# A change to a kernel

A Trainium2 kernel in raw Bass. Each change is traced through the code before it is run; then its result is given, and at the end why.

## The inputs

The reference program's inputs, by name, type and shape:

~~~text
L0_attn_x: float32 [4, 1024, 256]
L0_attn_w_qkv: float32 [768, 256]
L0_attn_w_proj: float32 [256, 256]
L0_attn_b_proj: float32 [256]
L0_attn_q_gamma: float32 [16]
L0_attn_q_beta: float32 [16]
L0_attn_k_gamma: float32 [16]
L0_attn_k_beta: float32 [16]
L0_ffn_w_gate: int32 [768, 256]
L0_ffn_w_up: int32 [768, 256]
L0_ffn_w_down: int32 [256, 768]
L1_attn_w_qkv: float32 [256, 768]
L1_attn_w_out: float32 [256, 256]
L1_attn_head_scales: float32 [8]
L1_ffn_norm_weight: float32 [256]
L1_ffn_router_weight: float32 [16, 256]
L1_ffn_router_bias: float32 [16]
L1_ffn_fc1_weight: float32 [12, 1024, 256]
L1_ffn_fc1_bias: float32 [12, 1024]
L1_ffn_fc2_weight: float32 [12, 256, 1024]
L1_ffn_fc2_bias: float32 [12, 256]
L1_ffn_constant_vectors: float32 [2, 256]
~~~

## The kernel

This version passes the check below. Parts that the changes do not touch are left out, as marked.

~~~python
from contextlib import ExitStack
import numpy as np
import concourse.bass as bass
from concourse import mybir
F32 = mybir.dt.float32
BF16 = mybir.dt.bfloat16
I32 = mybir.dt.int32
U32 = mybir.dt.uint32
ALU = mybir.AluOpType
ACT = mybir.ActivationFunctionType
AX = mybir.AxisListType
P = 128
BATCH, SEQ, DIM = 4, 1024, 256
TOKENS = BATCH * SEQ
TILES = TOKENS // P
TPB = SEQ // P
CD = DIM // P
BLK = 512
TPK = BLK // P
BLOCKS = TOKENS // BLK
# ... lines 21 to 23 left out
E, CAP = 16, 512
SLOT_COLS = 256 + 4
H0, D0 = 16, 16
G0 = 4
HG0 = H0 // G0
QK0_EPS = 1e-6
VS0 = 32
QK_COLS = 2 * H0 * D0
# ... lines 32 to 38 left out
C_IDENT, C_MASK_Q, C_MASK_K, C_BEFORE, C_COS, C_SIN, C_IOTA, C_DIRS, C_NAMES, C_SPARE = np.cumsum(
# ... lines 40 to 48 left out
    half = D0 // 2
# ... lines 50 to 53 left out
    for at, table in ((C_COS, cos), (C_SIN, sin)):
# ... lines 55 to 63 left out
class Alloc:
# ... lines 65 to 73 left out
    def sem(self, name):
        self.sems.append(self.nc.alloc_semaphore(f"{self.phase}_{name}"))
# ... lines 76 to 81 left out
        self.nc, self.phase, self.end = nc, phase, nc.sbuf_usable_end // 32 * 32
# ... lines 83 to 85 left out
def phase_qkv0(nc, d, keep, stacks, shared):
    with ExitStack() as ctx:
        a = Alloc(nc, ctx, "a")
        const = keep["const"]
        ident = const[:, C_IDENT:C_IDENT + P]
# ... lines 91 to 111 left out
        QK = [a.ps(f"QK{i}", [P, QK_COLS]) for i in range(2)]
        V = a.ps("V", [P, DIM])
        YT = [a.ps(f"YT{i}", [P, QK_BLK, P]) for i in range(2)]
# ... lines 115 to 125 left out
        yt_ready, hi_done, lo_done = (a.sem(n) for n in ("yt_ready", "hi_done", "lo_done"))
# ... lines 127 to 133 left out
        def _(sp):
# ... lines 135 to 140 left out
            def store(b, h, pieces=1):
                for k in range(pieces):
                    sp.wait_ge(lo_done, b * TPB + h * TPK + (k + 1) * TPK // pieces)
# ... lines 144 to 172 left out
        def _(pool):
# ... lines 174 to 195 left out
        def _(pe):
            pe.wait_ge(centred, 1)
            def qk(b, t):
# ... lines 199 to 204 left out
                for c in range(CD):
                    mm = pe.matmul(QK[t % 2][:], xT[:, h, c, at:at + P], wT[:, c, 0:QK_COLS],
                                   start=(c == 0), stop=(c == CD - 1))
                mm.then_inc(qk_ready, 1)
            def values(b, t):
                n = b * TPB + t
                h, at = t // TPK, (t % TPK) * P
                if not (first(b) and t < 1):
                    pe.wait_ge(v_done, n)
                for c in range(CD):
                    mm = pe.matmul(V[:], xT[:, h, c, at:at + P], wT[:, c, QK_COLS:3 * DIM],
                                   start=(c == 0), stop=(c == CD - 1))
                mm.then_inc(v_ready, 1)
            def turn(b, t):
                n = b * TPB + t
                pe.wait_ge(y_done, n + 1)
                if not (first(b) and t < 2):
                    pe.wait_ge(lo_done, n - 1)
                for i in range(QK_BLK):
                    mm = pe.matmul(YT[t % 2][:, i], y[:, t % 4, i * P:(i + 1) * P], ident, is_transpose=True,
                                   start=(i == 0), stop=(i == QK_BLK - 1), skip_group_check=True)
                mm.then_inc(yt_ready, 1)
# ... lines 227 to 248 left out
        def _(act):
            for h in range(2):
                act.sem_inc(parts_out[h], 16)
# ... lines 252 to 254 left out
            act.activation(neg[:], ident, ACT.Copy, scale=-1.0).then_inc(neg_set, 1)
            act.wait_ge(vaug_set, 1)
            def steps(b, lo, hi):
                for k in range(lo, hi):
# ... lines 259 to 267 left out
                    if old:
# ... lines 269 to 271 left out
                        act.activation(at[:, 0], YT[t % 2][:], ACT.Copy).then_inc(hi_done, 1)
                        act.wait_ge(turned_low, n - 2)
                        act.activation(at[:, 1], YT[t % 2][:], ACT.Copy).then_inc(lo_done, 1)
                    if k < TPB:
# ... lines 276 to 281 left out
                        act.activation(vaug[:, k % 4, :, 0:D0], V[:].rearrange("p (h c) -> p h c", h=H0),
                                       ACT.Copy).then_inc(v_done, 1)
# ... lines 284 to 290 left out
        def _(dve):
# ... lines 292 to 379 left out
        self.outT = nc.alloc_sbuf_tensor_at("x_outT", [P, SEQ // BLK, BLK], F32, offset=top - 4 * 1024)
# ... lines 381 to 415 left out
class Stacks0:
# ... lines 417 to 422 left out
    def add(self, a, buffers):
        for i in buffers:
            self.q.append(self.shared.q0 if i == 0 else a.sb(f"qst{i}", [P, PAIRS0, SEQ], F32R))
            self.k.append(self.shared.k0 if i == 0 else a.sb(f"kst{i}", [P, PAIRS0, SEQ], F32R))
            self.v.append(self.shared.v0[i] if i < 2 else a.sb(f"vst{i}", [P, TPB, G0, VS0]))
            self.qk_in.append(a.sem(f"q_in{i}"))
            self.v_in.append(a.sem(f"v_in{i}"))
    def load(self, sp, d, b, hg, what="qkv"):
# ... lines 431 to 439 left out
        if "v" in what:
            src = d["v0"][tok, hg * G0 * VS0:(hg + 1) * G0 * VS0].rearrange("(t p) c -> p t c", p=P)
            sp.dma_start(self.v[hg][:].rearrange("p t j c -> p t (j c)"), src).then_inc(self.v_in[hg], 16)
def phase_attention0(nc, d, keep, weights, stacks, shared):
    HALVES = SEQ // BLK
    ROUNDS = HALVES * TPB
    UNITS = ROUNDS * G0
    TPH = TPB // HALVES
    HALF_STEPS = PAIRS0 * TPH * R0
    ORDER = [0, 2, 1, 3]
    STEPS = HALVES * HALF_STEPS
    GROUPS = BATCH * HG0
# ... lines 452 to 457 stand in the diff
    K = len(PAIRS1) * D0
    KM = K + HALVES1
    BUFS = HG0
    MROWS = R0 * PAIRS0 * HALVES1 * TPH
    ROW_DMAS = 16 * R0 * PAIRS0
    ONES_DMAS = 16 * BUFS * R0
    ZERO_ROWS = 4
    def place(s):
        return s + sum(s >= first for first in TURN_UNITS)
    def bank(s):
        return place(s) % SBANKS
# ... lines 469 to 475 stand in the diff
        return g == GROUPS - 1 and s >= WIDE_FROM
    def head_of(g, s):
        return s % G0 if g == GROUPS - 1 and s // G0 > WIDE_FROM // G0 else ORDER[s % G0]
    def exps_before(at):
        return sum(place(s) < at for s in range(UNITS)) - sum(place(s) - LAPS >= at for s in range(UNITS))
    def step_at(x):
        return x // HALF_STEPS, x // (R0 * PAIRS0) % TPH, x // R0 % PAIRS0, R0 - 1 - x % R0
    with ExitStack() as ctx:
        a = Alloc(nc, ctx, "b", stacks.alloc)
        stacks.add(a, range(stacks.EARLY, BUFS))
        qst, kst, vst, q_in, v_in = stacks.q, stacks.k, stacks.v, stacks.qk_in, stacks.v_in
        ident = keep["const"][:, C_IDENT:C_IDENT + P]
        probs = a.sb("probs", [P, RING, BLK])
        outT = shared.outT
        maxima = a.sb("maxima", [P, HALVES, R0 * PAIRS0, TPH])
        mhalves = a.sb("mhalves", [P, P // MROWS, R0 * PAIRS0, HALVES1, TPH])
        mrows = a.sb("mrows", [HALVES * MROWS, P])
        ones = a.sb("ones", [HALVES1, 1, SEQ])
        zero = a.sb("zero", [P, ZERO_ROWS * SLOT_COLS])
        PM = [a.ps(f"PM{i}", [P, HALVES, BLK]) for i in range(MTILES)]
        PS = [a.ps(f"PS{i}", [P, BLK]) for i in range(SBANKS)]
        PO = a.ps("PO", [P, BLK])
        PT = PS[TURN_PLACES[0] % SBANKS][:, 0:P]
        WIDE = [*(tile[:, kh] for tile in PM for kh in range(HALVES)),
                *(PS[b][:] for b in (bank(WIDE_FROM - 2), bank(WIDE_FROM - 1), TURN_PLACES[0] % SBANKS))]
        def score_bank(g, s):
            return WIDE[(s - WIDE_FROM) % WBANKS] if wide(g, s) else PS[bank(s)][:]
# ... lines 503 to 506 left out
        scores, exped, pv_done, out_copied = (a.sem(n) for n in ("scores", "exped", "pv_done", "out_copied"))
        out_stored = [a.sem(f"out_stored{i}") for i in range(HALVES)]
        zeroed, zero_out = a.sem("zeroed"), a.sem("zero_out")
        FIRST_TOKENS, MORE_TOKENS = slice(0, SEQ), slice(SEQ, (BATCH - 1) * SEQ)
# ... lines 511 to 518 left out
        def _(sp):
            def rows(u):
                g, half = u // HALVES, u % HALVES
                sp.wait_ge(m_copied, u + 1)
                for r in range(R0):
                    for p in range(PAIRS0):
                        at, first_row = r * ROWS0 + K, half * MROWS + (r * PAIRS0 + p) * HALVES1 * TPH
                        sp.dma_start(qst[g % BUFS][at:at + HALVES1, p, half * BLK:(half + 1) * BLK].bitcast(F32),
# ... lines 527 to 533 stand in the diff
            sp.wait_ge(shared.qkv_stored, shared.QKV_DMAS)
            stacks.load(sp, d, 0, 1)
            rows(0)
            for g in range(GROUPS):
                if g > 0:
                    store(g - 1, 1)
                rows(HALVES * g + 1)
# ... lines 541 to 551 stand in the diff
                store(g, 0)
                if g + 1 < GROUPS:
                    rows(HALVES * (g + 1))
                if g == 0:
                    stacks.load(sp, d, 0, 3)
                if g == HG0:
                    for half in range(HALVES):
# ... lines 559 to 563 left out
                if g == GROUPS - 3:
                    sp.wait_ge(zero_out, 16 * ZERO_DMAS)
                    for half in range(HALVES):
# ... lines 567 to 572 left out
            for half in range(HALVES):
# ... lines 574 to 576 left out
        def _(pool):
# ... lines 578 to 581 left out
            for i in range(BUFS):
# ... lines 583 to 587 left out
            def cut_maxima(u):
                half = u % HALVES
# ... lines 590 to 598 left out
            for u in range(TURNS):
# ... lines 600 to 619 left out
                if u == TURNS - 2:
                    pool.wait_ge(shared.bproj_in, 16)
                    for n in range(2):
                        pool.wait_ge(shared.xin_in[n], 16)
                        pool.tensor_tensor(shared.xin[:, n], shared.xin[:, n],
                                           shared.bproj[:].unsqueeze(1).to_broadcast([P, TPK, DIM]), ALU.add)\
                            .then_inc(shared.biased, 1)
            assert (TURNS - FIRST_BLANKS) * BLANKS >= ZERO_DMAS
            pool.wait_ge(zero_out, 16 * ZERO_DMAS)
# ... lines 629 to 635 stand in the diff
                n, buf, first = g * STEPS + x, g % BUFS, half * BLK + t * P
                at = slice(r * ROWS0, r * ROWS0 + K)
                if kh == 0:
                    pe.wait_ge(max_taken, n + 1)
                mm = pe.matmul(PM[n % MTILES][:, kh], qst[buf][at, p, first:first + P],
                               kst[buf][at, p, kh * BLK:(kh + 1) * BLK], start=True, stop=True)
                if kh == HALVES - 1:
                    mm.then_inc(max_scores, 1)
            def max_products(g, x):
                if x == 0:
                    pe.wait_ge(q_in[g % BUFS], (g // BUFS + 1) * turns)
                for kh in range(HALVES):
                    max_product(g, x, kh)
# ... lines 649 to 664 stand in the diff
                if s == 0:
                    pe.wait_ge(v_in[g % BUFS], (g // BUFS + 1) * 16)
                if s % (UNITS // HALVES) == 0:
                    pe.wait_ge(rows_in, (HALVES * g + half + 1) * ROW_DMAS)
                p, r = head_of(g, s) // R0, head_of(g, s) % R0
                free, w = place(s) - SBANKS, s - WIDE_FROM
                if wide(g, s):
                    if w < MTILES * HALVES:
                        pe.wait_ge(max_taken, MTILES + TURNS * HALF_STEPS)
                    elif w == WBANKS - 1:
                        pe.wait_ge(m_copied, TURNS)
                    else:
                        pe.wait_ge(exped, g * UNITS + s - WBANKS + (w < WBANKS) + 1 + SBANKS)
                elif free == TURN_PLACES[0]:
                    pe.wait_ge(m_copied, HALVES * g + 2)
                elif free == TURN_PLACES[1] and g + 1 < GROUPS:
                    pe.wait_ge(m_copied, HALVES * g + 3)
                else:
                    pe.wait_ge(exped, g * UNITS + exps_before(free + 1) + SBANKS)
                at = slice(r * ROWS0, r * ROWS0 + KM)
                pe.matmul(score_bank(g, s), kst[g % BUFS][at, p, kt * P:(kt + 1) * P],
                          qst[g % BUFS][at, p, half * BLK:(half + 1) * BLK], start=True, stop=True).then_inc(scores, 1)
                x = AHEAD + s // HALVES
                ahead, x = g + x // STEPS, x % STEPS
                if ahead < GROUPS:
# ... lines 690 to 707 stand in the diff
            for x in range(HALF_STEPS + LEAD, AHEAD):
                max_products(0, x)
# ... lines 710 to 727 stand in the diff
                mine = slice(u % HALVES * MROWS, (u % HALVES + 1) * MROWS)
                act.wait_ge(m_turned, u + 1)
# ... lines 730 to 743 stand in the diff
                for s in range(UNITS):
# ... lines 745 to 755 stand in the diff
            def take(n):
                half, t, p, r = step_at(n % STEPS)
                if n % HALF_STEPS == 0 and n // HALF_STEPS >= HALVES:
                    dve.wait_ge(m_cut, n // HALF_STEPS - 1)
                dve.wait_ge(max_scores, n + 1)
                dve.tensor_reduce(maxima[:, half, r * PAIRS0 + p, t:t + 1], PM[n % MTILES][:].rearrange("p h n -> p (h n)"),
                                  AX.X, ALU.max).then_inc(max_taken, 1)
            for n in range(TURNS * HALF_STEPS):
# ... lines 764 to 787 left out
HPS = SEQ // BLK
def lagged(b, h, lag):
    m = h - lag
    if m >= HPS or (first(b) and m < 0):
        return None
    return b * HPS + m, m % 2, first(b)
# ... lines 794 to 867 left out
def phase_ffn0(nc, d, keep, weights, shared):
    with ExitStack() as ctx:
        a = Alloc(nc, ctx, "c", weights.alloc)
        const = keep["const"]
        ident = const[:, C_IDENT:C_IDENT + P]
# ... lines 873 to 876 left out
        LATE_TOKENS = slice((BATCH - 1) * SEQ, TOKENS)
# ... lines 878 to 881 left out
        x1 = a.sb("x1", [P, 2, TPK, DIM])
        x1T = a.sb("x1T", [P, HALVES1, CD, BLK], F32R)
# ... lines 884 to 895 left out
        TR = [a.ps(f"TR{i}", [P, BLK]) for i in range(2)]
        PG = [a.ps(f"PG{i}", [P, BLK]) for i in range(2)]
        PU = [a.ps(f"PU{i}", [P, BLK]) for i in range(2)]
        PO = [a.ps(f"PO{i}", [P, BLK]) for i in range(2)]
        QK = [PG[0], PG[1], PU[0], PU[1]]
        prep, vset = a.sem("prep"), a.sem("vset")
        seen = a.sem("seen")
        names = ("weighed", "att2_high", "att2_low", "projected", "summed1",
                 "stat1", "aggr1", "std1", "rstd1", "x1_done", "x1_turned", "x1_high", "x1_low", "gated", "upped", "silu", "hidden", "h_high", "h_low",
                 "downed", "summed2", "stat2", "aggr2", "std2", "rstd2", "x2_done", "x2_turned", "x2_high", "x2_low",
                 "qk_ready", "hi_done", "lo_done", "v_ready", "v_copied")
        S = {n: a.sem(n) for n in names}
        x2_out = [a.sem(f"x2_out{i}") for i in range(2)]
        halves_out = a.sem("halves_out")
# ... lines 910 to 915 stand in the diff
            def step(b, h):
                if now := lagged(b, h, 0):
                    n, i, new = now
                    if n == 0:
                        sp.wait_ge(shared.last_stored, 16)
                        sp.dma_start(totals[:], shared.totals_of(d, LATE_TOKENS)).then_inc(totals_in, 16)
# ... lines 922 to 924 left out
                    if n == BLOCKS - HPS:
                        sp.wait_ge(shares_out, 16)
                    if not new:
# ... lines 928 to 931 left out
                if (b, h) == (BATCH - 1, HPS):
# ... lines 933 to 935 left out
                    sp.wait_ge(S["weighed"], BLOCKS)
                    load_keys1(sp, d, 0, shared.q1, shared.k1, shared.q1_in)
                    sp.wait_ge(S["summed1"], BLOCKS * TPK)
                    load_values1(sp, d, 0, shared.v1[0], shared.v1_in)
                if now := lagged(b, h, 2):
                    n, i, new = now
                    tok = slice(n * BLK, (n + 1) * BLK)
                    sp.wait_ge(S["x2_done"], (n + 1) * TPK)
                    sp.dma_start(d["x2"][tok, :].rearrange("(p t) c -> p (t c)", p=P), x2[:, i].rearrange("p t c -> p (t c)"))\
                      .then_inc(x2_out[i] if n < BLOCKS - 1 else shared.ffn_stored, 16)
            block_pipeline(sp, step, LAG)
            for k in range(4):
                sp.wait_ge(S["lo_done"], BLOCKS * 4 + k + 1)
# ... lines 949 to 953 left out
            sp.wait_ge(halves_out, 16 * BLOCKS)
        @block.gpsimd
        def _(pool):
# ... lines 957 to 964 left out
            def step(b, h):
                if (now := lagged(b, h, 0)) and not now[2]:
                    n, i, new = now
# ... lines 968 to 970 left out
                if now := lagged(b, h, 1):
                    n, i, new = now
# ... lines 973 to 978 left out
        def _(pe):
            def turn(out, src, count):
                for c in range(CD):
                    for t in range(TPK):
                        mm = pe.transpose(out[c][:, t * P:(t + 1) * P], src[:, t, c * P:(c + 1) * P], ident)
                    mm.then_inc(count, 1)
            def product(out, lhs, rhs, chunks):
                for k, (left, right) in enumerate(PAIRS1):
                    for c in range(chunks):
                        mm = pe.matmul(out, lhs(left, c), rhs(right, c), start=(k == 0 and c == 0),
                                       stop=(k == len(PAIRS1) - 1 and c == chunks - 1))
                return mm
# ... lines 991 to 996 stand in the diff
                    turn(TR, x2[:, i], S["x2_turned"])
            def turn_x1(b, h):
                if now := lagged(b, h, 0):
                    n, i, new = now
                    pe.wait_ge(S["x1_done"], (n + 1) * TPK)
                    if lagged(b, h, 2):
                        pe.wait_ge(S["lo_done"], n * 4)
                    turn(PG, x1[:, i], S["x1_turned"])
            def step(b, h):
                now = lagged(b, h, 1)
                if now:
                    n, i, new = now
                    pe.wait_ge(S["x1_low"], (n + 1) * CD)
                    if not (new and i == 0):
                        pe.wait_ge(S["lo_done"], n * 4)
                for k in range(HC):
                    if k == 3:
                        turn_x2(b, h)
                    if now:
                        if not (new and i == 0 and k < 2):
                            pe.wait_ge(S["hidden"], n * HC + k - 1)
                        for w, out, done in ((wgate, PG, "gated"), (wup, PU, "upped")):
                            product(out[k % 2][:], lambda s, c: w[:, s, c, k * P:(k + 1) * P], lambda s, c: x1T[:, s, c, :],
                                    CD).then_inc(S[done], 1)
                if now := lagged(b, h, 0):
                    n, i, new = now
                    pe.wait_ge(S["att2_low"], (n + 1) * CD)
                    for t in range(TPK):
# ... lines 1025 to 1028 left out
                        product(PO[t % 2][:, 0:DIM], lambda s, c: att2T[:, s, c, t * P:(t + 1) * P],
                                lambda s, c: wproj[:, s, c, :], CD).then_inc(S["projected"], 1)
                if now := lagged(b, h, 2):
                    n, i, new = now
                    pe.wait_ge(S["x2_low"], (n + 1) * CD)
                    pe.wait_ge(S["hidden"], (n + 2) * HC if lagged(b, h, 1) else BLOCKS * HC)
# ... lines 1035 to 1049 left out
                for t in range(TPK):
                    if t == TPK // 2:
                        turn_x1(b, h)
                    if now:
                        n, i, new = now
# ... lines 1055 to 1065 left out
        def _(act):
            for i in range(2):
                act.sem_inc(v_out[i], 16)
            act.sem_inc(halves_out, 16)
            act.wait_ge(prep, 1)
            act.activation(warm[:], eps[:], ACT.Sqrt)
            def deviation(which, i, n, count, done):
                act.wait_ge(S[count], (n + 1) * TPK)
                act.activation(std[:, which], moments[:, which, :, 1], ACT.Sqrt, bias=eps[:, 0:1]).then_inc(S[done], 1)
            def high_halves(n, xT, banks, name):
                for c in range(CD):
                    act.wait_ge(S[name + "_turned"], n * CD + c + 1)
                    act.activation(xT[:, 0, c], banks[c][:], ACT.Copy).then_inc(S[name + "_high"], 1)
            def step(b, h):
                gated = lagged(b, h, 1)
                for k in range(HC):
                    if k == 3 and (now := lagged(b, h, 2)):
                        high_halves(now[0], x2T, TR, "x2")
                    if k == 2 and (now := lagged(b, h, 0)) and now[0] > 0:
                        n, i, new = now
                        act.wait_ge(S["weighed"], n + 1)
                        act.wait_ge(S["projected"], n * TPK)
                        for c in range(CD):
                            act.activation(att2T[:, 0, c], att[:, c], ACT.Copy).then_inc(S["att2_high"], 1)
                    if gated:
                        n, i, new = gated
                        act.wait_ge(S["gated"], n * HC + k + 1)
                        if not (new and i == 0 and k < 2):
                            act.wait_ge(S["hidden"], n * HC + k - 1)
                        act.activation(gate[:, k % 2], PG[k % 2][:], ACT.Silu).then_inc(S["silu"], 1)
                if now := lagged(b, h, 2):
                    n, i, new = now
                    act.wait_ge(v_out[i], stored(b, h, 2))
                    if n == 0:
                        act.wait_ge(prep, PREP)
                    for t in range(TPK):
                        act.wait_ge(S["v_ready"], n * TPK + t + 1)
                        act.activation(vaug[:, i, :, t, :, 0:D1],
                                       PO[t % 2][:, 0:DIM].rearrange("p (g j c) -> p g j c", g=HG1, j=G1),
                                       ACT.Copy).then_inc(S["v_copied"], 1)
# ... lines 1106 to 1115 stand in the diff
                    act.wait_ge(S["v_copied"], (n + 1) * TPK)
                    act.dma_start(values1(d, n // HPS)[:, :, i].rearrange("g p c -> p g c"),
                                  vaug[:, i].rearrange("p g t j c -> p g (t j c)"))\
                       .then_inc(v_out[i] if n < BLOCKS - 1 else shared.ffn_stored, 16)
                    if n < BLOCKS - 1:
# ... lines 1121 to 1126 stand in the diff
            for i in range(2):
                dve.sem_inc(x2_out[i], 16)
            dve.sem_inc(S["lo_done"], 4)
            dve.sem_inc(S["weighed"], 1)
            dve.sem_inc(S["att2_high"], CD)
            dve.sem_inc(S["att2_low"], CD)
            def moments_of(which, src, n, count, done):
# ... lines 1134 to 1137 left out
                dve.sem_inc(seen, 1)
# ... lines 1139 to 1152 left out
            def weigh(b, h):
                if (now := lagged(b, h, 0)) and now[0] > 0:
                    n, i, new = now
# ... lines 1156 to 1160 left out
            def step(b, h):
                gated = lagged(b, h, 1)
                for k in range(HC):
                    if k == 0:
                        weigh(b, h)
                    if k == 3 and (now := lagged(b, h, 2)):
# ... lines 1167 to 1169 left out
                    if gated:
                        n, i, new = gated
# ... lines 1172 to 1178 left out
                if now := lagged(b, h, 0):
                    n, i, new = now
                    dve.wait_ge(shared.biased, n + 1)
                    for t in range(TPK):
                        dve.wait_ge(S["projected"], n * TPK + t + 1)
                        dve.tensor_tensor(s1[:, t], xin[:, i, t], PO[t % 2][:, 0:DIM], ALU.add).then_inc(S["summed1"], 1)
                    moments_of(0, s1[:], n, "summed1", "1")
                if now := lagged(b, h, 2):
                    n, i, new = now
                    dve.wait_ge(halves_out, n * 16 + 16)
                    for k in range(4):
# ... lines 1190 to 1192 left out
                        dve.tensor_tensor(halves[:, 1, k], QK[k][:], halves[:, 0, k], ALU.subtract)\
                           .then_inc(S["lo_done"], 1)
                if now := lagged(b, h, 0):
                    n, i, new = now
                    norm(0, s1[:], x1[:, i], n, "1", "x1_done")
                now = lagged(b, h, 1)
                for t in range(TPK):
                    if t == TPK // 2 and (other := lagged(b, h, 0)):
                        low_halves(other[0], x1T, [bank[:] for bank in PG], "x1")
                    if now:
                        n, i, new = now
                        dve.wait_ge(S["downed"], n * TPK + t + 1)
                        dve.tensor_tensor(s2[:, t], x1[:, i, t], PO[t % 2][:, 0:DIM], ALU.add).then_inc(S["summed2"], 1)
                if now:
                    moments_of(1, s2[:], now[0], "summed2", "2")
                if now := lagged(b, h, 1):
                    n, i, new = now
# ... lines 1210 to 1232 left out
class Routed:
    def __init__(self, nc, ctx, shared):
# ... lines 1235 to 1237 left out
        self.sums_in = [a.sem(f"sums_in{n}") for n in range(BLOCKS)]
# ... lines 1239 to 1244 left out
class Routing:
    UNITS = [(0, TPB), (TPB, TPB), (2 * TPB, TPB), (3 * TPB, TPK), (3 * TPB + TPK, TPK)]
    ORIGINS = [48, 96, 144, 185]
    STEPS = 20
# ... lines 1249 to 1256 left out
    SEND_COPY = 24
# ... lines 1258 to 1260 left out
    SCATTER = 47
    BEHIND = SCATTER - SEND_COPY
# ... lines 1263 to 1285 left out
        self.before = a.sb("before", [P, P], BF16)
# ... lines 1287 to 1332 left out
        first, count = cls.UNITS[u]
# ... lines 1334 to 1384 left out
    def send_sums(self, sp, outT, g, half):
# ... lines 1386 to 1388 left out
        for j in range(G1):
            rows = slice(j * P // G1, (j + 1) * P // G1)
            sp.dma_start(self.totals[rows, half], outT[j * VS1 + D1:j * VS1 + D1 + 1, half]).then_inc(self.totals_in[half], 16)
# ... lines 1392 to 1421 left out
    def wait_shares_free(self, sp, b):
        sp.wait_ge(self.logits_ready, self.parts_through(b if b + 1 < BATCH else len(self.UNITS) - 1))
# ... lines 1424 to 1426 left out
    def multiply(self, pe, ident, spare, u, k):
# ... lines 1428 to 1430 left out
        if n is not None:
# ... lines 1432 to 1437 left out
            for t in range(TPK):
                for c in range(CD):
                    mm = pe.matmul(out[:, t // 2, t % 2 * DIM:(t % 2 + 1) * DIM],
                                   self.sums[b % 2][:, n % HPS, c, t * P:(t + 1) * P],
                                   self.wout[:, c, :], start=(c == 0), stop=(c == CD - 1))
            mm.then_inc(self.projected, 1)
        n = self.block_at(u, k, self.TURN)
        if n is not None:
# ... lines 1446 to 1449 left out
            for c in range(CD):
                for t in range(TPK):
                    mm = pe.transpose(out[:, c, t * P:(t + 1) * P], self.tokens.x3[:, n * TPK + t, c * P:(c + 1) * P], ident)
            mm.then_inc(self.x3_turned, 1)
        if part := self.part_at(u, k):
# ... lines 1455 to 1460 left out
            for t in part[1]:
                i, at = (start + t) // TPK % HPS, (start + t) % TPK * P
                for c in range(CD):
                    mm = pe.matmul(out[:, 0, t * E:(t + 1) * E], self.x3T[b % 2][:, i, c, at:at + P],
                                   self.wrn[:, c, :], start=(c == 0), stop=(c == CD - 1))
            mm.then_inc(self.logits_ready, 1)
# ... lines 1467 to 1502 left out
    def choose(self, dve, u, k):
# ... lines 1504 to 1520 left out
        for i, first in enumerate(self.STATS[:len(self.blocks(u))]):
# ... lines 1522 to 1535 left out
        if n is not None:
            dve.wait_ge(self.stat, (n + 1) * TPK)
            dve.sem_inc(self.seen, 1)
# ... lines 1539 to 1585 left out
        if k == self.EXPS + 1:
# ... lines 1587 to 1593 left out
            dve.sem_inc(self.seen, 1)
        for tile in self.tiles_at(u, k, self.CHOICE + 5):
            t = tile % TPB
            best = dve.max(self.best[:, t], self.prob[:, t])
            if tile == start + count - 1:
                best.then_inc(step, 1)
                past(7)
                dve.sem_inc(self.seen, 1)
# ... lines 1602 to 1673 left out
    def send(self, pool, d, u, k):
        start, count = self.UNITS[u]
        if self.SCATTER <= k < self.SCATTER + count * TOP_K:
            t, c = (start + (k - self.SCATTER) // TOP_K) % TPB, (k - self.SCATTER) % TOP_K
            if k == self.SCATTER:
                pool.wait_ge(self.routed, u + 1)
                pool.wait_ge(self.xn_done, start + count)
                pool.sem_inc(self.pool_seen, 1)
# ... lines 1682 to 1703 left out
def experts(nc, ctx, d, keep, weights, tokens, shared, banks):
    ST = CAP // P
    PLAIN = E_MLP - E_COPY
    TR, PH, PY = banks
    WARM = (50, 8)
    a, over = Alloc(nc, ctx, "f", shared.alloc), Overlay(nc, "f")
    ident = keep["const"][:, C_IDENT:C_IDENT + P]
# ... lines 1711 to 1769 left out
    def sync(sp):
# ... lines 1771 to 1802 left out
        sp.wait_ge(out_done, 16 * BLOCKS)
        sp.wait_ge(last_out, 16 * ST)
    def tensor(pe):
        def turn(s, i):
            n = s * 2 + i
            pe.wait_ge(x_in[i], (s + 1) * 16)
            for c in range(CD):
                if not is_first(s, i):
                    pe.wait_ge(x_low, (n - 1) * CD + c + 1)
                for t in range(ST):
                    mm = pe.transpose(TR[c][:, t * P:(t + 1) * P], x[:, i, t, c * P:(c + 1) * P], ident)
                mm.then_inc(turned, 1)
        def up(s, i):
# ... lines 1816 to 1818 left out
            for f in range(FC):
# ... lines 1820 to 1822 left out
                for k, (w, half) in enumerate(((w1_high, 0), (w1_high, 1), (w1_low, 0))):
                    for c in range(CD):
                        mm = pe.matmul(PH[f % 4][:], w[:, c, at], xT[:, half, c, :], start=(k == 0 and c == 0),
                                       stop=(k == 2 and c == CD - 1))
                mm.then_inc(h_ready, 1)
        def down(n, i, new):
            pe.wait_ge(w2_done, n + 1)
            for t in range(ST):
# ... lines 1831 to 1833 left out
                for f in range(FC):
                    if t == 0:
                        pe.wait_ge(h_left, n * FC + f + 1)
                    for k, (hidden, w) in enumerate(((h_high, w2_high), (h_low, w2_high), (h_high, w2_low))):
                        mm = pe.matmul(PY[t % 2][:], hidden[:, f, at], w[:, i, f, :], start=(f == 0 and k == 0),
                                       stop=(f == FC - 1 and k == 2))
                mm.then_inc(y_ready, 1)
# ... lines 1841 to 1855 left out
    def scalar(act):
# ... lines 1857 to 1864 left out
        def scale(n, i):
            for t in range(ST):
                act.wait_ge(y_done, n * ST + t + 1)
                act.activation(y[:, i, t], y[:, i, t], ACT.Copy, scale=coef[:, i, t:t + 1]).then_inc(y_scaled, 1)
                if isinstance(n, int) and n == 0:
                    scale_plain(t)
        def body(s, i):
            n = s * 2 + i
            for c in range(CD):
                act.wait_ge(turned, n * CD + c + 1)
                act.activation(xT[:, 0, c], TR[c][:], ACT.Copy).then_inc(x_high, 1)
# ... lines 1876 to 1904 left out
    def gpsimd(pool):
        pool.sem_inc(y_free, 2)
# ... lines 1907 to 1916 left out
        pool.wait_ge(tokens.x3_out, 16 * (BLOCKS - HPS))
        pool.wait_ge(tokens.last_x3_out, 16 * HPS)
        for n in range(LAST):
# ... lines 1920 to 1925 left out
            for t in range(ST):
                pool.wait_ge(y_scaled, n * ST + t + 1)
                pool.sem_inc(pool_seen, 1)
                add(y[:, i, t], to[:, i, t:t + 1])
            pool.wait_ge(sent, 16 * (n + 1) * (ST + 1) + (16 if n > 0 else -16))
            pool.sem_inc(y_free, 1)
# ... lines 1932 to 1949 left out
        pool.wait_ge(out_done, 16 * BLOCKS)
        for t in range(ST):
            pool.wait_ge(last_normed, t + 1)
            pool.sem_inc(pool_seen, 1)
# ... lines 1954 to 2073 left out
def phase_layer1(nc, d, keep, weights, tokens, shared):
    K = len(PAIRS1) * D1
    KM = K + HALVES1
    BUFS = HG1
    GROUPS = BATCH * HG1
    RING = 8
    SBANKS, MTILES = 3, 2
    STEP_LIST = [(qt, kh) for qt in range(TPB) for kh in range(qt // TPK + 1)]
    ROUND_LIST = [(half, kt) for half in range(HPS) for kt in range((half + 1) * TPK)]
    STEPS, ROUNDS = len(STEP_LIST), len(ROUND_LIST)
    UNITS = ROUNDS * G1
# ... lines 2085 to 2120 left out
    with ExitStack() as ctx:
        a = Alloc(nc, ctx, "d", shared.alloc)
        const = keep["const"]
        ident = const[:, C_IDENT:C_IDENT + P]
        qst = [shared.q1] + [a.sb(f"qst{i}", [P, G1, SEQ], F32R) for i in range(1, BUFS)]
        kst = [shared.k1] + [a.sb(f"kst{i}", [P, G1, SEQ], F32R) for i in range(1, BUFS)]
        vst = shared.v1 + [a.sb(f"vst{i}", [P, TPB, G1, VS1]) for i in range(2, BUFS)]
        probs = a.sb("probs", [P, RING, BLK])
        outT = a.sb("outT", [P, HPS, BLK])
# ... lines 2130 to 2135 left out
        PM = [a.ps(f"PM{i}", [P, G1, BLK]) for i in range(MTILES)]
        PS = [a.ps(f"PS{i}", [P, BLK]) for i in range(SBANKS)]
        PO = a.ps("PO", [P, BLK])
        PT = PS[TURN_PLACE % SBANKS][:, 0:P]
        setup, ones_set = a.sem("setup"), a.sem("ones_set")
        q_in = [shared.q1_in] + [a.sem(f"q_in{i}") for i in range(1, BUFS)]
# ... lines 2142 to 2146 left out
        scores, exped, masked, pv_done, out_copied = (
# ... lines 2148 to 2159 left out
        def _(sp):
# ... lines 2161 to 2212 left out
        def _(pe):
            pe.sem_inc(pv_done, RING // G1)
            pe.wait_ge(setup, 2)
            def max_product(g, t, j):
# ... lines 2217 to 2222 left out
                mm = pe.matmul(PM[n % MTILES][:, j, 0:w], qst[g % BUFS][0:K, j, qt * P:(qt + 1) * P],
                               kst[g % BUFS][0:K, j, kh * BLK:kh * BLK + w], start=True, stop=not diagonal)
                if j == G1 - 1:
                    if diagonal:
                        for i in range(G1):
                            mm = pe.matmul(PM[n % MTILES][:, i, w - P:w], identb, mask_q, start=False, stop=True)
# ... lines 2229 to 2232 left out
            def values(g, r):
                half, kt = ROUND_LIST[r]
                q0, w = queries(half, kt)
                if r == 0:
                    pe.wait_ge(v_in[g % BUFS], (g // BUFS + 1) * 16)
                if DIAGONAL[r]:
                    pe.wait_ge(masked, g * MASKS + masks_through(r))
                else:
                    pe.wait_ge(exped, g * UNITS + (r + 1) * G1 + SBANKS)
                if kt == 0:
                    pe.wait_ge(out_copied, g * HPS + half + 1)
                for j in range(G1):
                    mm = pe.matmul(PO[j * VS1:(j + 1) * VS1, q0 - half * BLK:q0 - half * BLK + w],
                                   vst[g % BUFS][:, kt, j, :], probs[:, (r * G1 + j) % RING, 0:w], start=(kt == 0),
                                   stop=(kt == (half + 1) * TPK - 1), tile_position=(0, j * VS1))
                mm.then_inc(pv_done, 1)
            def slot(g, i):
                left = groups_left(g)
                half, kt = ROUND_LIST[i]
# ... lines 2252 to 2297 left out
        def _(pool):
# ... lines 2299 to 2327 left out
        def _(act):
# ... lines 2329 to 2333 left out
            def copy_out(g, half):
                act.wait_ge(pv_done, g * ROUNDS + HALF_ROUNDS[half] + RING // G1)
                if g > 0:
                    act.wait_ge(route.sums_in[half], g * route.SUM_DMAS)
                    act.wait_ge(route.totals_made[half], g)
                act.activation(outT[:, half], PO[:], ACT.Copy).then_inc(out_copied, 1)
# ... lines 2340 to 2364 left out
        def _(dve):
# ... lines 2366 to 2408 left out
def program(nc, d):
# ... lines 2410 to 2413 left out
    with ExitStack() as ctx:
        keep = {"const": ctx.enter_context(nc.sbuf_tensor("const", [P, C_COLS], F32))}
# ... lines 2416 to 2471 left out
~~~

## The check

Each version is built for the chip and then run in the instruction-level simulator with its race detector on. The run must end, and the outputs must be finite and agree with the reference within bounds. A version can fail by a data race, a semaphore race, a deadlock, NaN or inf, wrong values, a read of memory that it has not written, or a refusal by the build. The simulator fills memory that was never written with NaN and refuses most reads of bytes that still belong to an earlier tile.

## Change 1, to the kernel above

~~~diff
--- before.py
+++ after.py
@@ -452,6 +452,9 @@
     TURNS = GROUPS * HALVES
     AHEAD = 24
     TURN_UNITS = [24, 56]
+    BURST, BEHIND = 2, 3
+    VPARTS = G0 // BURST
+    VCOLS = BLK // VPARTS
     LEAD = 3
     RING = 16
     SBANKS, MTILES = 3, 2
@@ -469,7 +472,7 @@
     TURN_PLACES = [place(first) - 1 for first in TURN_UNITS]
     LAPS = UNITS + len(TURN_UNITS)
     assert LAPS % SBANKS == 0 and HALF_STEPS % MTILES == 0 and UNITS % RING == 0
-    assert len({at % SBANKS for at in TURN_PLACES}) == 1 and all(first % G0 == 0 for first in TURN_UNITS)
+    assert len({at % SBANKS for at in TURN_PLACES}) == 1 and all(first % BURST == 0 for first in TURN_UNITS)
     WIDE_FROM = TURN_UNITS[0]
     WBANKS = MTILES * HALVES + SBANKS
     def wide(g, s):
@@ -527,7 +530,7 @@
                                      mrows[first_row:first_row + HALVES1 * TPH, :]).then_inc(rows_in, 16)
             def store(g, half):
                 b, hg = g // HG0, g % HG0
-                sp.wait_ge(out_copied, g * HALVES + half + 2)
+                sp.wait_ge(out_copied, (g * HALVES + half + 2) * VPARTS)
                 last = (g, half) == (GROUPS - 1, HALVES - 1)
                 sp.dma_start(d["att0"][hg, :, b * SEQ + half * BLK:b * SEQ + (half + 1) * BLK], outT[:, half])\
                   .then_inc(shared.last_stored if last else out_stored[half], 16)
@@ -541,11 +544,11 @@
                 if g == 0:
                     stacks.load(sp, d, 0, 2)
                 if g > 0 and (g - 1) // HG0 + 1 < BATCH:
-                    sp.wait_ge(pv_done, g * ROUNDS + RING // G0)
+                    sp.wait_ge(pv_done, (g * ROUNDS + RING // G0) * VPARTS)
                     stacks.load(sp, d, (g - 1) // HG0 + 1, (g - 1) % HG0)
                 if g == GROUPS - 2:
                     sp.wait_ge(shares_out, 16)
-                    sp.wait_ge(pv_done, g * ROUNDS + RING // G0)
+                    sp.wait_ge(pv_done, (g * ROUNDS + RING // G0) * VPARTS)
                     for n in range(2):
                         shared.load_sums(sp, d, n)
                         shared.load_tokens(sp, d, n)
@@ -629,7 +632,7 @@
             pool.wait_ge(shared.biased, 2)
         @block.tensor
         def _(pe):
-            pe.sem_inc(pv_done, RING // G0)
+            pe.sem_inc(pv_done, RING // G0 * VPARTS)
             turns = 16 * QK_DMAS0
             def max_product(g, x, kh):
                 half, t, p, r = step_at(x)
@@ -649,16 +652,18 @@
             def turn_max(u):
                 pe.wait_ge(m_cut, u + 1)
                 pe.transpose(PT, mhalves[:].rearrange("p n r i m -> p (n r i m)"), ident).then_inc(m_turned, 1)
-            def values(g, R):
+            def values(g, R, first, end):
                 half, kt = R // TPB, R % TPB
-                pe.wait_ge(exped, g * UNITS + (R + 1) * G0 + SBANKS)
+                cols = slice(first * VCOLS, end * VCOLS)
+                if first == 0:
+                    pe.wait_ge(exped, g * UNITS + (R + 1) * G0 + SBANKS)
                 if kt == 0:
-                    pe.wait_ge(out_copied, g * HALVES + half + 1)
+                    pe.wait_ge(out_copied, (g * HALVES + half) * VPARTS + end)
                 for i in range(G0):
                     j = head_of(g, R * G0 + i)
-                    mm = pe.matmul(PO[j * VS0:(j + 1) * VS0, :], vst[g % BUFS][:, kt, j, :], probs[:, (R * G0 + i) % RING],
-                                   start=(kt == 0), stop=(kt == TPB - 1), tile_position=(0, j * VS0))
-                mm.then_inc(pv_done, 1)
+                    mm = pe.matmul(PO[j * VS0:(j + 1) * VS0, cols], vst[g % BUFS][:, kt, j, :], probs[:, (R * G0 + i) % RING, cols],
+                                   start=(kt == 0 and first == 0), stop=(kt == TPB - 1), tile_position=(0, j * VS0))
+                mm.then_inc(pv_done, end - first)
             def score(g, s):
                 R = s // G0
                 half, kt = R // TPB, R % TPB
@@ -690,18 +695,17 @@
                     if x == 0 and s % HALVES == 0:
                         pe.wait_ge(q_in[ahead % BUFS], (ahead // BUFS + 1) * turns)
                     max_product(ahead, x, s % HALVES)
-            def burst(g, R):
-                for s in range(R * G0, (R + 1) * G0):
+            def burst(g, k):
+                for s in range(k * BURST, (k + 1) * BURST):
                     score(g, s)
                 for i, first in enumerate(TURN_UNITS):
                     u = HALVES * g + 1 + i
-                    if first == (R + 1) * G0 and u < TURNS:
+                    if first == (k + 1) * BURST and u < TURNS:
                         pe.wait_ge(exped, g * UNITS + exps_before(TURN_PLACES[i] - SBANKS + 1) + SBANKS)
                         turn_max(u)
-                if R > 0:
-                    values(g, R - 1)
-                elif g > 0:
-                    values(g - 1, ROUNDS - 1)
+                of, v = (g, k - BEHIND) if k >= BEHIND else (g - 1, k - BEHIND + ROUNDS * VPARTS)
+                if of >= 0:
+                    values(of, v // VPARTS, v % VPARTS, v % VPARTS + 1)
             for x in range(HALF_STEPS + LEAD):
                 max_products(0, x)
             turn_max(0)
@@ -710,18 +714,21 @@
             pe.wait_ge(ones_set, ONES_DMAS)
             pe.wait_ge(m_copied, 1)
             for g in range(GROUPS):
-                for R in range(ROUNDS if g < GROUPS - 1 else WIDE_FROM // G0):
-                    burst(g, R)
-            s = WIDE_FROM
-            for R in range(WIDE_FROM // G0 + 1, ROUNDS + 2):
-                while s < min((R + 1) * G0, UNITS):
+                for k in range((UNITS if g < GROUPS - 1 else WIDE_FROM) // BURST):
+                    burst(g, k)
+            s, v = WIDE_FROM, WIDE_FROM // BURST - BEHIND
+            if v % VPARTS:
+                values(GROUPS - 1, v // VPARTS, v % VPARTS, VPARTS)
+            for R in range(-(-v // VPARTS), ROUNDS):
+                while s < min((R + 3) * G0, UNITS):
                     score(GROUPS - 1, s)
                     s += 1
-                values(GROUPS - 1, R - 2)
+                for part in range(VPARTS):
+                    values(GROUPS - 1, R, part, part + 1)
         @block.scalar
         def _(act):
             act.sem_inc(exped, SBANKS)
-            act.sem_inc(out_copied, 1)
+            act.sem_inc(out_copied, VPARTS)
             for half in range(HALVES):
                 act.sem_inc(out_stored[half], 16)
             def copy_rows(u):
@@ -730,14 +737,15 @@
                 if u >= HALVES:
                     act.wait_ge(rows_in, (u + 1 - HALVES) * ROW_DMAS)
                 act.activation(mrows[mine], PT[mine], ACT.Copy).then_inc(m_copied, 1)
-            def copy_out(g, half):
-                act.wait_ge(pv_done, g * ROUNDS + (half + 1) * TPB + RING // G0)
+            def copy_out(g, half, part):
+                act.wait_ge(pv_done, (g * ROUNDS + (half + 1) * TPB + RING // G0 - 1) * VPARTS + part + 1)
                 act.wait_ge(out_stored[half], g * 16 + 16)
-                act.activation(outT[:, half], PO[:], ACT.Copy).then_inc(out_copied, 1)
+                cols = slice(part * VCOLS, (part + 1) * VCOLS)
+                act.activation(outT[:, half, cols], PO[:, cols], ACT.Copy).then_inc(out_copied, 1)
             def unit(g, s):
                 act.wait_ge(scores, g * UNITS + s + 1)
                 if s % G0 == 0:
-                    act.wait_ge(pv_done, g * ROUNDS + s // G0 + 1)
+                    act.wait_ge(pv_done, (g * ROUNDS + s // G0 + 1) * VPARTS)
                 act.activation(probs[:, s % RING], score_bank(g, s), ACT.Exp).then_inc(exped, 1)
             copy_rows(0)
             for g in range(GROUPS):
@@ -745,11 +753,14 @@
                     unit(g, s)
                     if s + 1 in TURN_UNITS and (u := HALVES * g + 1 + TURN_UNITS.index(s + 1)) < TURNS:
                         copy_rows(u)
-                    if s == G0 - 1 and g > 0:
-                        copy_out(g - 1, 1)
-                    if s == UNITS // HALVES + G0 - 1:
-                        copy_out(g, 0)
-            copy_out(GROUPS - 1, 1)
+                    for part in range(VPARTS):
+                        at = (part + BEHIND) * BURST - (VPARTS - 1) * BURST - 1
+                        if s == at and g > 0:
+                            copy_out(g - 1, 1, part)
+                        if s == (UNITS // HALVES + at if g < GROUPS - 1 else UNITS // HALVES + 2 * G0 - 1):
+                            copy_out(g, 0, part)
+            for part in range(VPARTS):
+                copy_out(GROUPS - 1, 1, part)
         @block.vector
         def _(dve):
             dve.sem_inc(max_taken, MTILES)
@@ -910,6 +921,7 @@
         v_out = [a.sem(f"v_out{i}") for i in range(2)]
         PREP = 2
         LAG = 2
+        LAST_FILLS = 16
         block = ctx.enter_context(nc.Block())
         @block.sync
         def _(sp):
@@ -991,6 +1003,10 @@
             def turn_x2(b, h):
                 if now := lagged(b, h, 2):
                     n, i, new = now
+                    if n == BLOCKS - 1:
+                        pe.wait_ge(S["lo_done"], BLOCKS * 4)
+                        for _ in range(LAST_FILLS):
+                            pe.matmul(PG[0][:, 0:P], ident, ident, start=True, stop=True)
                     pe.wait_ge(S["x2_done"], (n + 1) * TPK)
                     if n > 0:
                         pe.wait_ge(S["x2_low"], n * CD)
@@ -1106,10 +1122,6 @@
                 if now := lagged(b, h, 0):
                     n, i, new = now
                     deviation(0, i, n, "aggr1", "std1")
-                    high_halves(n, x1T, PG, "x1")
-                if now := lagged(b, h, 1):
-                    n, i, new = now
-                    deviation(1, i, n, "aggr2", "std2")
                 if now := lagged(b, h, 2):
                     n, i, new = now
                     tok = slice(n * BLK, (n + 1) * BLK)
@@ -1121,6 +1133,11 @@
                         act.wait_ge(S["lo_done"], (n + 1) * 4 + 4)
                         act.dma_start(d["qk1"][:, :, tok].rearrange("a p n -> p a n"),
                                       halves[:].rearrange("p s k n -> p (s k) n")).then_inc(halves_out, 16)
+                if now := lagged(b, h, 0):
+                    high_halves(now[0], x1T, PG, "x1")
+                if now := lagged(b, h, 1):
+                    n, i, new = now
+                    deviation(1, i, n, "aggr2", "std2")
             block_pipeline(act, step, LAG)
         @block.vector
         def _(dve):
~~~

### Trace

1. Hunks in order.
- Constants: BURST=2, BEHIND=3, VPARTS=2, VCOLS=256; the TURN_UNITS assert moves to `% BURST`.
- SP `store` and two `pv_done` waits are scaled by VPARTS; the PE seed of `pv_done` is 8.
- `values` is split into column parts of the single bank PO; it touches `exped`, `out_copied`, `pv_done` and the `start` flag.
- `burst` runs per 2 scores and issues part v = k-3; the tail of the last group is rewritten.
- ACT: `out_copied` seed 2, `copy_out` per part of PO into outT, new placement; the `unit` wait is scaled.
- ffn0: 16 filler matmuls into PG[0] at the last block; `high_halves(x1)` and `deviation(1)` move behind the ACT DMAs.

2. Numbers. HALVES=2, TPB=8, ROUNDS=16, G0=4, UNITS=64, GROUPS=16, RING=16, SBANKS=3. The assert holds, 24%2 and 56%2 are 0. PO is `[P, BLK]` fp32, 2 KiB per partition, one bank. Part 0 is columns 0:256, part 1 is columns 256:512, and both span all four quadrants of that bank (j*32). The shapes `probs[:, slot, cols]` [128,256] and PO [32,256] are legal for the PE.

3. Counting `pv_done`. The seed is 8 and each part adds 1. After global round G = g*16+R, part p, the value is 8+2G+p+1. `copy_out(g, half, part)` waits `(g*16+(half+1)*8+3)*2+part+1`. For g=0, half=0 this is 23 for part 0 and 24 for part 1. Round 7 part 0 gives 8+14+1=23 and round 7 part 1 gives 24. So the copy of part 0 waits for the last round's part 0 only. The `unit` wait (g*16+R+1)*2 equals 8+2(R-4)+2, both parts of round R-4, which frees the probs slot. That count is right.

4. Flags. `start=(kt == 0 and first == 0)`: part 0 clears the bits of the bank on each quadrant, part 1 at kt=0 finds its bits clear and overwrites. The Trainium skill, "PSUM — Partial Sum Buffer", gives this idiom for disjoint columns, and states that only bits are cleared, so the old data of part 1 stays readable. The order is always part 0 then part 1 of a round, and round 7 part 1 is issued before round 8 part 0. The accumulated values are sound.

5. Does the copy of part 0 meet a PE write to PO? Group 0, half 0. Burst k=17 issues scores 34, 35, then v=14, round 7 part 0, raising `pv_done` to 23. Burst k=18 issues scores 36, 37, then v=15, `values(0, 7, 1, 2)`. There first=1, so the `exped` wait is skipped, and kt=7, so the `out_copied` wait is skipped. On ACT, `at` = (part+3)*2-2-1 = 3 for part 0 and 5 for part 1, so the copies follow units 35 and 37. Copy part 0 reads PO[:, 0:256] once `pv_done` ≥ 23. The only waits in front of the v=15 matmuls are those of scores 36 and 37: `exped ≥ exps_before(free+1) + SBANKS`. With TURN_UNITS 24, place(36)=37, free=34, and the count of place(s)<35 is 34, units 0..33. place(37)=38, free=35, count 35, units 0..34. TURN_PLACES are 24 and 57, so neither special branch applies. Units 33 and 34 precede the copy on ACT. Nothing from ACT after unit 34 reaches the PE before v=15. In the other direction the copy waits for 23, not 24. The ACT read of columns 0:256 and the PE write of columns 256:512 are therefore unordered in one bank.

6. Is it a hazard with disjoint columns? The same page states that two engines on one bank and quadrant collide even at different addresses, and that guards go by bank and quadrant. The copy reads all 128 partitions and the four matmuls write all four quadrants. This is a PSUM bank conflict.

7. The copy of part 1 has the same shape. Burst k=19 issues v=16, `values(0, 8, 0, 1)`, waiting `out_copied ≥ (0*2+1)*2+1 = 3`: seed 2 plus the part 0 copy only. It also waits `exped ≥ (8+1)*4+3`, that is units 0..35, and scores 38, 39 need units through 36. The part 1 copy follows unit 37. The PE write of columns 0:256 is unordered with the ACT read of columns 256:512. The pattern repeats at each group boundary (k=0,1,2 issue v=29,30,31 of g-1, with copies after units 3 and 5).

8. Deadlock before that point? Unit s of round R needs both parts of round R-4, issued at k=2R-4, before scores of round R at k=2R. `values` of round R part 0 at k=2R+3 needs units through 4R+3, whose scores were issued by k=2R+1. Copy part 0 after unit 35 needs v=14, which needs scores 34, 35 and units through 31, all ahead of it. v=17 waits `out_copied ≥ 4`; the part 1 copy needs v=15 and unit 37, both earlier. `out_stored[half] ≥ 16` is met by the seed for g=0. No cycle forms in group 0.

9. SP. `store(0,0)` waits (0+0+2)*2 = 4 with seed 2: it needs 2 copies, both parts of half 0. Check against the old form: wait 2 with seed 1, one copy. The scaled count agrees. The reload wait (g*16+4)*2 = 8+32g covers both parts of all rounds of group g-1.

10. Tail of group 15. Bursts k=0..11 end at v=8, round 4 part 0. Then v=12-3=9, odd, so `values(15, 4, 1, 2)` runs, and R goes 5..15 with scores up to (R+3)*4. At R=5 scores 24..31 need units already reachable. Both copies of half 0 follow unit 39; scores to 39 are issued at R=7. At R=8 scores 40..43 precede `values(8,0)`; score 43 waits on `exped` for unit 36, which is ahead of the copies. No cycle, but `values(15,8,0,1)` again waits for the part 0 copy only.

11. ffn0. The fillers wait `lo_done ≥ 32`; with seed 4 this is 28 increments, blocks 0..6, so the DVE reads of QK for block 6 are complete. At that step `lagged(b, h, 1)` and `lagged(b, h, 0)` need m<2, and n=7 means h=3, so both give None and no gate product uses PG[0]. Some of the DVE reads of QK are in lines left out. In the ACT reorder, the `lo_done` wait now precedes `high_halves(x1)`; on DVE `lo_done` comes before `norm` and `low_halves`, and on PE `turn_x1` already waits `lo_done`, so the printed lines show no cycle. This phase runs after the attention phase in any case.

12. Weighing. Counts, flags and the tail hold. The missing order between the per-part copy out of PO and the PE write to the other half of the same bank is structural and is met first in group 0, half 0, after unit 35. The bytes are disjoint, so the outcome rests on the bank rule being enforced; a pass remains possible if only bytes are compared. The forecast is a data race in the form of a PSUM bank conflict on PO.

Verdict before the run: it fails with a data race (chance of passing: 17 in 100).

### Result

The version failed with a data race.

~~~text
PsumBankConflict: PSUM bank conflict (core 0): Activation READ(b_PO) and the earlier PE WRITE(b_PO) both use PSUM bank 7, partitions 0-31, and nothing orders them: the earlier instruction is PE instruction #475 and engine Activation is only synchronized with PE instructions through #470.
Prior Instruction I-2159 :  PE Matmult out=[dt.float32@b_PO_set+256:[[512, 32], [1, 256]]] in=[dt.float32@b_probs_set+6400:[[8192, 128], [1, 256]], dt.float32@x_v00_51_set+896:[[1024, 128], [1, 32]]] start_tensor_calc=False stop_tensor_calc=True tile_size=(128, 32) tile_position=(0, 0) 
Current Instruction I-8078 : ACT Activation wait:S[b_out_stored0]>=16 out=[dt.float32@x_outT_56_set:[[1024, 128], [1, 256]]] in=[dt.float32@b_PO_set:[[512, 128], [1, 256]], 0, 1, 0] func=ActivationFunctionType.Copy  update:S[b_out_copied]++1
~~~

## Trying a fix

Steps 5 to 7 found it. PE #475, writing PO+256 from probs+6400 (slot 12), opens v=15; ACT reads PO+0 knowing only #470, v=14's last. The sole PO bank needs whole-round waits both ways: `copy_out` on `pv_done`, `values` on `out_copied`.

~~~diff
--- before.py
+++ after.py
@@ -659,5 +659,5 @@
                     pe.wait_ge(exped, g * UNITS + (R + 1) * G0 + SBANKS)
                 if kt == 0:
-                    pe.wait_ge(out_copied, (g * HALVES + half) * VPARTS + end)
+                    pe.wait_ge(out_copied, (g * HALVES + half + 1) * VPARTS)
                 for i in range(G0):
                     j = head_of(g, R * G0 + i)
@@ -739,5 +739,5 @@
                 act.activation(mrows[mine], PT[mine], ACT.Copy).then_inc(m_copied, 1)
             def copy_out(g, half, part):
-                act.wait_ge(pv_done, (g * ROUNDS + (half + 1) * TPB + RING // G0 - 1) * VPARTS + part + 1)
+                act.wait_ge(pv_done, (g * ROUNDS + (half + 1) * TPB + RING // G0) * VPARTS)
                 act.wait_ge(out_stored[half], g * 16 + 16)
                 cols = slice(part * VCOLS, (part + 1) * VCOLS)
~~~

Both copies now follow both parts of a half's last round, and the next half's first write follows both copies. The new risk is deadlock: v=15 follows scores 36 and 37, needing units through 34, before the copy after unit 35; v=16 needs the copy after unit 37, whose score is already out. Group boundaries and the tail check likewise. The seed of 2 meets the first wait. The accumulation flags and the reordered ffn0 phase remain smaller risks. Chance of passing: 86 in 100.

The patched version stopped with an error in the simulator.

~~~text
RuntimeError: I-2159: start=False matmul into b_PO outside an open accumulation group in that PSUM bank (none started, already stopped, or the data belongs to another group): missing start=True?
~~~

### A second try, on top of the first

The bank conflict is no longer reported; a second fault that it hid now shows. The message stops I-2159, which the first message prints as the matmul into `b_PO_set+256` with start false, stop true and tile position (0, 0): j=0 of v=15, `values(0, 7, 1, 2)`. Just before it, v=14, `values(0, 7, 0, 1)`, has kt=7, so `stop=(kt == TPB - 1)` closes the group of that quadrant. The change narrowed `start` to `first == 0`, making the two column parts one group per quadrant, but left `stop` true in both parts. Part 1 then accumulates outside an open group. The stop must come only with the last part, `end == VPARTS`. Giving part 1 its own start would instead clear the written-bits of part 0 at kt=0. Both copies already wait for part 1, so they read closed groups.

~~~diff
--- before.py
+++ after.py
@@ -663,5 +663,5 @@
                     j = head_of(g, R * G0 + i)
                     mm = pe.matmul(PO[j * VS0:(j + 1) * VS0, cols], vst[g % BUFS][:, kt, j, :], probs[:, (R * G0 + i) % RING, cols],
-                                   start=(kt == 0 and first == 0), stop=(kt == TPB - 1), tile_position=(0, j * VS0))
+                                   start=(kt == 0 and first == 0), stop=(kt == TPB - 1 and end == VPARTS), tile_position=(0, j * VS0))
                 mm.then_inc(pv_done, end - first)
             def score(g, s):
~~~

Each quadrant's group now opens at round 0 or 8, part 0, and closes at round 7 or 15, part 1, with every matmul between them inside it. The four j tiles lie in separate quadrants. The tail call `values(15, 4, 1, 2)` has kt=4 and neither opens nor closes. No semaphore count moves. What remains is a fault further on, in the order of the copies, the tail of group 15 or the fillers in ffn0. Chance of passing: 87 in 100.

The patched version passed the check.

The passing run confirms that the new waits and the moved stop together satisfy the check; it was not run on a chip. The patch cures the bank conflict. It gives up overlapping part 0's copy with part 1's product, and part 1's copy with the next half's part 0 product, but keeps the column parts, the bursts and the ffn0 changes. The first try says that the bank needs whole-round waits both ways, which is too strict: the bank rule asks only for an order, so by that rule alone (not by the simulator's group rule) part 1's product could instead have waited for part 0's copy. That was not tried. The `copy_out` and `out_copied` edits were tested only together, so neither is proven alone. The printed lines show no other place to mend.

## Why change 1 failed

Two rules decide the case. The first is in the message and in the Trainium skill, "PSUM — Partial Sum Buffer": two engines on one bank and quadrant collide even at disjoint columns. The kernel before the change was protected because its one copy waited for the whole last round, and the next half's first write waited for that whole copy.

The second is a rule of the simulator: a matmul with `start=False` and without `skip_group_check=True` needs an accumulation group still open in its bank, and `stop=True` closes it. Before the change, each quadrant had one matmul per round, so the stop at `kt == TPB - 1` came with its last write. In the simulator, two column parts that share one start, and do not set `skip_group_check=True`, must also share one stop, on the last part. By the same page the stop flag has no observable effect on hardware, so this second fault is one of the check.

On a chip, an overlap in time of the copy and the write raises a collision error and can give the reader wrong data, by that page; not run.

The trace in hindsight. Step 5 decided the first fault: the wait of 23 against 24, with `values(0, 7, 1, 2)` unguarded, is the pair reported; step 6 supplied the bank rule. One sentence of step 5 is too narrow: `exped` is not the only wait in front of v=15, since score 36 also calls `max_product` with `kh` = 0, which waits on `max_taken`. That count comes from the vector engine's `take`, and the message shows that the pair stays unordered.

The second fault was missed. Step 4 examined `start` and the written-bits but not `stop`, which is true in both parts at kt=7, and step 12 then says that "Counts, flags and the tail hold". The flags did not hold in the simulator.

The first result settles the doubt of step 12: banks are compared, not bytes alone. The reverse conflict of steps 7 and 10 (the part 1 copy against the next half's part 0 write) was never reported on its own; in the patched version that write waits for both copies. Step 11 rested on left-out lines (`block_pipeline`, some of the DVE reads of QK); the patched version leaves its ffn0 lines unchanged and passes.

To carry over. When a change splits the writes and the copy-out of a PSUM tile into column parts with a count per part, check whether the parts share a bank and quadrant. If they do, every copy and every write in that bank and quadrant must be ordered one way or the other, across the parts too. Where one engine makes all the copies, as here, it is enough that each copy waits for the last write to any part and the next write waits for the last copy. For the simulator, parts that share one start, and do not set `skip_group_check=True`, must also share one stop, set on the last write of the last part.
